# A change to a kernel

A Trainium2 kernel in raw Bass. Each change is traced through the code before it is run; then its result is given, and at the end why.

## The inputs

From the reference program:

~~~python
kernel_name = 'mk_perceiver_d2_seqx_r2_5acb4f'
~~~

The reference program's inputs, by name, type and shape:

~~~text
x: float32 [32, 32, 512]
ctx_1024: float32 [32, 257, 512]
L0_xattn_Wq: float32 [512, 512]
L0_xattn_bq: float32 [512]
L0_xattn_Wk: float32 [512, 512]
L0_xattn_bk: float32 [512]
L0_xattn_Wv: float32 [512, 512]
L0_xattn_bv: float32 [512]
L0_xattn_Wo: float32 [512, 512]
L0_xattn_bo: float32 [512]
L0_attn_Wq: float32 [512, 512]
L0_attn_Wk: float32 [512, 512]
L0_attn_Wv: float32 [512, 512]
L0_attn_gate_w: float32 [512, 512]
L0_attn_gate_b: float32 [512]
L0_attn_p_w: float32 [512, 512]
L0_attn_p_b: float32 [512]
L0_attn_out_w: float32 [512, 512]
L0_attn_out_b: float32 [512]
L0_attn_clock_w: float32 [512, 16]
L0_attn_clock_b: float32 [16]
L0_attn_ln1_g: float32 [512]
L0_attn_ln1_b: float32 [512]
L0_attn_ln2_g: float32 [512]
L0_attn_ln2_b: float32 [512]
L0_attn_mlp_w1: float32 [512, 2048]
L0_attn_mlp_b1: float32 [2048]
L0_attn_mlp_w2: float32 [2048, 512]
L0_attn_mlp_b2: float32 [512]
L0_ffn_Wg: float32 [512, 2048]
L0_ffn_bg: float32 [2048]
L0_ffn_Wu: float32 [512, 2048]
L0_ffn_bu: float32 [2048]
L0_ffn_Wd: float32 [2048, 512]
L0_ffn_bd: float32 [512]
L0_ffn_Wq: float32 [512, 512]
L0_ffn_keys: float32 [4, 64, 2, 64]
L0_ffn_down_embed: float32 [2048, 512]
L0_ffn_up_embed: float32 [2048, 512]
L1_xattn_ln_g: float32 [512]
L1_xattn_ln_b: float32 [512]
L1_xattn_Wq: float32 [512, 1024]
L1_xattn_Wkv: float32 [512, 2048]
L1_xattn_Wm: float32 [512, 1024]
L1_xattn_Wo: float32 [1024, 512]
L1_xattn_bo: float32 [512]
L1_attn_A: float32 [128]
L1_attn_Wb: float32 [512, 128]
L1_attn_bb: float32 [128]
L1_attn_Wc: float32 [128, 512]
L1_attn_bc: float32 [512]
L1_attn_Wd: float32 [512, 512]
L1_attn_bd: float32 [512]
L1_attn_Wdelta: float32 [512, 128]
L1_attn_bdelta: float32 [128]
L1_ffn_fast_b: float32 [16, 16]
L1_ffn_w_fc: float32 [2048, 512]
L1_ffn_w_proj: float32 [512, 2048]
L1_ffn_u: float32 [2048, 16]
L1_ffn_v: float32 [16, 512]
L1_ffn_gate: float32 []
~~~

## The kernel

This version passes the check below. Parts that the changes do not touch are left out, as marked.

~~~python
import numpy as np
import concourse.bass as bass
from concourse import mybir
from contextlib import ExitStack
B, L, D = 32, 32, 512
N = B * L
M = 257
KT_ = D // 128
TT = N // 128
C2 = N // 512
F = 2048
NQ = F // 512
# ... lines 13 to 59 left out
TABLE_AT, at = {}, 0
# ... lines 61 to 69 left out
COLUMN_AT, at = {}, 0
# ... lines 71 to 74 left out
def perceiver(nc, dram, out):
# ... lines 76 to 81 left out
    with ctx:
        def sb(name, shape, dt=f32):
            return ctx.enter_context(nc.sbuf_tensor(name, shape, dt))
        def sem(name):
            return ctx.enter_context(nc.semaphore(name))
# ... lines 87 to 106 left out
        value_turn = sb("value_turn", [128, 4, 4, 256])
# ... lines 108 to 121 left out
        with ExitStack() as until_last:
            def part(name, shape):
                return until_last.enter_context(nc.sbuf_tensor(name, shape, f32r))
            y_low = part("y_low", [128, 4, N])
            y_high = part("y_high", [128, 4, N])
            hid_high, hid_low = part("hid_high", [128, 4, N]), part("hid_low", [128, 4, N])
            over(2 * 2048)
            piece_high = part("piece_high", [128, PIECES, 4, 128])
            piece_low = part("piece_low", [128, PIECES, 4, 128])
            xn_high, xn_low = part("xn_high", [128, 4, N]), part("xn_low", [128, 4, N])
# ... lines 132 to 157 left out
                return until_last.enter_context(nc.sbuf_tensor(name, shape, f32r))
            over(4096)
            late_high = rounded_part("late_high", [128, 2, 4, 512])
            lq_high, lk_high = rounded_part("lq_high", [128, 4, N]), rounded_part("lk_high", [128, 4, N])
            first_low = rounded_part("first_low", [128, 4, 4, 512])
            ctx_high = rounded_part("ctx_high", [128, 4, N])
            over(4608)
            lq_low, lk_low = rounded_part("lq_low", [128, 4, N]), rounded_part("lk_low", [128, 4, N])
            first_high = rounded_part("first_high", [128, 2, 4, 512])
        with ExitStack() as until_last:
            def small_ints(name, shape):
                return until_last.enter_context(nc.sbuf_tensor(name, shape, mybir.dt.bfloat16))
            over(28672 + 10240)
            rank_eq, count_eq = small_ints("rank_eq", [128, 256, 8]), small_ints("count_eq", [128, 128, 8])
            iota8, rank8 = small_ints("iota8", [128, 64, 8]), small_ints("rank8", [128, 1, 8])
            keys8, counts8 = small_ints("keys8", [128, 2 * PH, 8]), small_ints("counts8", [128, PH, 8])
        rank_eq, count_eq, iota8, rank8, keys8, counts8 = (x[:, :, :] for x in (rank_eq, count_eq, iota8, rank8, keys8, counts8))
        with ExitStack() as until_last:
            over(28672 + 4608)
            count_tab = small_ints("count_tab", [128, TT, NQ * 4 * PH * 2])
            over(1024)
            rank_tab = small_ints("rank_tab", [128, TT, PH * NKEYS * 2])
            over(16912 - 8192)
            chosen = small_ints("chosen", [128, 2048])
        Yh, Yl = sb("Yh", [128, 4, N], f32r), sb("Yl", [128, 4, N], f32r)
        dp_high, dp_low = [dp_high_even, dp_high_odd], [dp_low_even, dp_low_odd]
        Hh, Hl = sb("Hh", [128, 4, N], f32r), sb("Hl", [128, 4, N], f32r)
        tern_up, tern_down = sb("tern_up", [128, 2, 4, 512], f32r), sb("tern_down", [128, 16, 512], f32r)
        def region(spec, base=R, limit=RN):
            got, at = {}, 0
            for name, shape in spec:
                n = int(np.prod(shape))
                ap = base[:, at:at + n]
                if len(shape) == 2:
                    ap = ap.rearrange("p (a b) -> p a b", a=shape[0])
                elif len(shape) == 3:
                    ap = ap.rearrange("p (a b c) -> p a b c", a=shape[0], b=shape[1])
                got[name] = ap
                at += n
            assert at <= limit, (at, limit)
            return got
        banks = [ctx.enter_context(nc.psum_tensor(f"bank{i}", [128, 512], f32)) for i in range(8)]
        act_bank_full, act_bank_free = sem("act_bank_full"), sem("act_bank_free")
        dve_bank_full, dve_bank_free = sem("dve_bank_full"), sem("dve_bank_free")
        slot_full = [sem(f"slot_full{i}") for i in range(6)]
        spilled = [sem(f"spilled{i}") for i in range(2)]
        q_full = [sem(f"q_full{i}") for i in range(2)]
# ... lines 205 to 211 stand in the diff
        last_stored = sem("last_stored")
        stage_done = sem("stage_done")
        act_step, dve_step, pool_step = sem("act_step"), sem("dve_step"), sem("pool_step")
        in_consts, in_xT, in_xtm, in_ctx32 = sem("in_consts"), sem("in_xT"), sem("in_xtm"), sem("in_ctx32")
        in_small = sem("in_small")
        xn_tile = sem("xn_tile")
        a_std, a_var = sem("a_std"), sem("a_var")
        cx_ready, top_ready, topexp_ready = sem("cx_ready"), sem("top_ready"), sem("topexp_ready")
        w_ready, w_stored, m_loaded, mt_ready, m_zero = (sem("w_ready"), sem("w_stored"), sem("m_loaded"),
                                                         sem("mt_ready"), sem("m_zero"))
        n_var, n_std = sem("n_var"), sem("n_std")
        out_stored = sem("out_stored")
        S = {n: sem(n) for n in (
            "b_ckln", "b_clock", "b_gsp", "b_gcs", "b_gcp", "b_pdif", "b_pexp", "b_sq", "b_rn", "b_cos",
            "a_khi", "a_qhi", "a_whi", "a_wlo", "a_chi", "a_clo", "a_nm", "a_xn", "a_ahi", "a_ctx", "c_topin", "c_topexp", "c_p", "c_kb", "c_fac", "c_ee", "c_mul", "c_y", "c_wq", "c_simw",
            "w_high", "w_low", "x_high", "x_low", "h_high", "h_low",
            "d_self", "d_zero", "d_max", "d_ct", "d_chi", "d_clo", "d_whi", "d_wlo", "d_last",
            "d_lhi", "d_llo", "d_xhi", "d_xlo", "d_phi", "d_plo",
            "e_a", "e_sp", "e_cum", "e_exp", "e_hh", "e_wd", "e_wdb", "f_abs", "f_rs", "f_round", "f_tern",
            "f_vhi", "f_vlo", "f_yhi", "f_hi", "f_q", "f_lo", "f_zhi", "n_plain")}
        class Units:
            def __init__(self, banks):
                self.banks, self.at, self.n = banks, {}, 0
            def new(self, key):
                assert key not in self.at, key
                self.at[key] = self.n
                self.n += 1
                return self.n - 1
        UA, UV = Units(banks[0:4]), Units(banks[4:8])
        loads, slot_of, load_no, uses = [], {}, {}, [0] * 6
        turn = [0]
        def plan(name, src, slots=None):
            if slots is None:
                s = turn[0] % 6
                turn[0] += 1
            else:
                s = slots
            uses[s] += 1
            slot_of[name], load_no[name] = s, uses[s]
            loads.append((name, s, src))
        def rows4(w, r0=0, c0=0, nc_=512):
            return dram[w][r0:r0 + 512, c0:c0 + nc_].rearrange("(k p) n -> p k n", p=128)
        for n_, w in (("aq", "L0_xattn_Wq"), ("ak", "L0_xattn_Wk"), ("av", "L0_xattn_Wv"), ("ao", "L0_xattn_Wo"),
                      ("bv", "L0_attn_Wv"), ("bq", "L0_attn_Wq"), ("bk", "L0_attn_Wk"), ("bg", "L0_attn_gate_w"),
                      ("bp", "L0_attn_p_w"), ("bo", "L0_attn_out_w")):
            plan(n_, rows4(w))
        pieces, piece_no = [], {}
# ... lines 259 to 324 left out
        RD = region([("vtail", (2, 1024)), ("pt", (4, 512))], base=R2, limit=4096)
        RD["vt"] = Y[:, :, :].rearrange("p b (a n) -> p b a n", a=4)
# ... lines 327 to 330 left out
        two_moved = RD["pt"].rearrange("p (i b) n -> p i (b n)", i=2)
        probs_moved = [two_moved[:, i].rearrange("p (c b n) -> p c b n", c=4, b=2) for i in range(2)]
        prob_turn = [prob_turn, two_moved[:, 1].rearrange("p (j b n) -> p j b n", j=4, b=2)]
        def at_edge(pr):
            return pr in (0, PAIRS - 1)
# ... lines 336 to 401 left out
        def ch(c):
            return slice(512 * c, 512 * c + 512)
        def cs(cc):
            return slice(CT * cc, CT * cc + CT)
        def tl(t):
            return slice(128 * t, 128 * t + 128)
        block = ctx.enter_context(nc.Block())
        @block.tensor
        def _(pe):
# ... lines 411 to 422 left out
            def open_dve(key):
                u = UV.new(key)
                if u >= 4:
                    pe.wait_ge(dve_bank_free, u - 3)
                return UV.banks[u % 4]
            def on_act(key):
                pe.wait_ge(act_bank_free, UA.at[key] + 1)
            def on_dve(key):
                pe.wait_ge(dve_bank_free, UV.at[key] + 1)
# ... lines 432 to 435 left out
            def free_after_dve(name):
                released[name] = (dve_bank_full, UV.n)
# ... lines 438 to 582 left out
            def scores(o):
                heads = [open_act(("s", o, h)) for h in range(4)]
                for i in range(4):
                    for h in range(4):
                        hp = slice(32 * h, 32 * h + 32)
# ... lines 588 to 590 left out
                for tt in range(TT):
# ... lines 592 to 595 left out
                    for i in range(4):
                        tok = slice(128 * tt + 32 * i, 128 * tt + 32 * i + 32)
                        for h in range(4):
                            hp = slice(32 * h, 32 * h + 32)
# ... lines 600 to 611 left out
            def values(o):
                for u in range(4):
# ... lines 614 to 620 left out
                    b = open_dve(("pv", o, u))
                    for t in range(2):
                        tt = 2 * u + t
                        for h in range(4):
                            for i in range(4):
                                r = slice(32 * i, 32 * i + 32)
# ... lines 627 to 629 left out
            def turn(o):
                on_dve(("pv", o, 3))
# ... lines 632 to 705 left out
            def down(name, j, ready, first, then=None):
                for c in range(C2):
                    pe.wait_ge(ready, first + 8 * j + (4 * c + 4 if (name, j) == ("b2", 0) else 7 + c))
                    for o in range(4):
                        b = open_dve((name, j, c, o))
                        split_linear(b, (name, j), o, hid_high, hid_low, c).then_inc(dve_bank_full, 1)
                        if c == C2 - 1:
                            piece_used[piece_no[((name, j), o)]] = (dve_bank_full, UV.n)
# ... lines 714 to 751 left out
            for j in range(NQ):
                for o in range(4):
# ... lines 754 to 759 left out
                    piece_used[piece_no[(("cu", j), o)]] = (dve_bank_full, UV.n)
                down("cd", j, S["h_low"], 32)
            released["pieces"] = (dve_bank_full, UV.n)
# ... lines 763 to 863 left out
            def value_blocks(bb):
                for blk in range(2):
                    for half in range(2):
                        b = open_dve(("vt", bb, blk, half))
                        for o in range(4):
                            last = nc.tensor.transpose(b[:, tl(o)], kts[bb // 2 % 2][:, 4 * half + o, bb % 2, 128 * blk:128 * blk + 128],
                                                       tab("ident"))
                        last.then_inc(dve_bank_full, 1)
            def attention_scores(bb):
                tk = slice(32 * (bb % 2), 32 * (bb % 2) + 32)
                for half in range(2):
                    two = [open_act(("sc", bb, 2 * half + par)) for par in range(2)]
                    for c in range(4):
                        for par in range(2):
                            rows = slice(64 * par, 64 * par + 64)
                            last = mm(two[par][32 * c:32 * c + 32, 0:289], RDx["q"][rows, bb // 2 % 2, 4 * half + c, tk],
                                      batch_keys(bb)[rows, 4 * half + c, :], start=True, stop=True, tile_position=(64 * par, 32 * c))
                            if c == 3:
                                last.then_inc(act_bank_full, 1)
            def out_rows(pr):
                on_dve(("pv", 2 * pr + 1))
                b = open_act(("ot", pr))
                for i in range(2):
                    for half in range(2):
                        last = nc.tensor.transpose(b[:, tl(2 * i + half)], RDx["aot"][:, i, tl(half)], tab("ident"))
                last.then_inc(act_bank_full, 1)
            def prob_blocks(bb):
                on_act(("sc", bb, 3))
                for blk in range(2):
                    b = open_dve(("prT", bb, blk))
                    for g in range(4):
                        last = nc.tensor.transpose(b[:, tl(g)], probs(bb, g, 128 * blk, 128), tab("ident"))
                    last.then_inc(dve_bank_full, 1)
            def prob_tail(pr):
                b = open_dve(("ptail", pr))
                for g in range(4):
                    last = nc.tensor.transpose(b[:, tl(g)], RDa["p"][:, g, 256:384], tab("ident"))
                last.then_inc(dve_bank_full, 1)
            def weighted(bb):
                i = bb % 2
                on_dve(("ptail", bb // 2))
                b = open_dve(("pv", bb))
                def part(lhs, rhs, first, row, stop):
                    for g in range(4):
                        for c in range(4):
                            o, par = 4 * (g // 2) + c, g % 2
                            if row is None:
                                of = rhs[:, 2 * par:2 * par + 2, 32 * o:32 * o + 32]
                            else:
                                of = rhs[:, 128 * o + 64 * par:128 * o + 64 * par + 64].rearrange("p (a n) -> p a n", a=2)
                            last = mm(b[32 * c:32 * c + 32, 64 * g:64 * g + 64].rearrange("p (a n) -> p a n", a=2),
                                      lhs(g, c), of,
                                      start=(first and g == 0), stop=stop, tile_position=(row or 0, 32 * c),
# ... lines 917 to 923 stand in the diff
                if i == 0:
                    pe.wait_ge(tail_full[bb // 2 % 2], 32 * (bb // 4 + 1))
                part(lambda g, c: RDx["ptail"][64 * i:64 * i + 33, 0, 128 * g + 32 * c:128 * g + 32 * c + 32], RD["vtail"][64 * i:64 * i + 33, bb // 2 % 2], False, 64 * i, True
                     ).then_inc(dve_bank_full, 1)
            pe.wait_ge(S["d_wlo"], 1)
            memory(0, range(4))
            pe.wait_ge(S["d_wlo"], 2)
            memory(0, range(4, 7))
            features(3, 1)
            memory(0, range(7, 8))
            pe.wait_ge(S["d_llo"], 1)
            for h in range(2):
                b = open_act(("mrow", h))
                for k in range(4):
                    for i, (c_, w_) in enumerate(((last_high, wmh), (last_low, wmh), (last_high, wml))):
                        last = mm(b[0:32, :], c_[:, k, :], w_[:, h, k, :], start=(k == 0 and i == 0), stop=(k == 3 and i == 2))
                last.then_inc(act_bank_full, 1)
            projections()
            memory(1, EARLY)
            def output(cc):
                for h in range(2):
                    weight(("dw", h))
                for o in range(4):
                    b = open_dve(("dw", cc, o))
                    for k in range(8):
                        last = mm(b[:, 0:CT], W(("dw", k // 4))[:, k % 4, tl(o)], OUT1[:, k, :], start=(k == 0), stop=(k == 7))
                    last.then_inc(dve_bank_full, 1)
            for pr in range(PAIRS):
                b0, b1 = 2 * pr, 2 * pr + 1
                def fill(*units):
                    if pr + 1 < PAIRS:
                        memory(pr + 1, [o for o in units if pr or o not in EARLY])
                on_dve(("mem", pr, 4))
                on_act(("mem", pr, OT1 - 1))
                pe.wait_ge(q_full[pr % 2], 16 * (pr // 2 + 1))
                pe.wait_ge(S["d_self"], pr + 1)
                attention_scores(b0)
                if pr:
                    weighted(b0 - 1)
                if at_edge(pr):
                    value_blocks(b0)
                fill(2, 3)
                attention_scores(b1)
                if at_edge(pr):
                    value_blocks(b1)
                fill(4)
                fill(0, 1)
# ... lines 971 to 975 left out
                if at_edge(pr):
                    prob_blocks(b0)
                fill(5)
                if at_edge(pr):
# ... lines 980 to 1008 left out
            for c in range(C2):
# ... lines 1010 to 1013 left out
                linear(b[:, :], e_delta_b, slice(0, 128), Y, ch(c)).then_inc(act_bank_full, 1)
# ... lines 1015 to 1017 left out
            for c in range(C2):
                b = open_dve(("bb", c))
                linear(b[:, :], e_delta_b, slice(128, 256), Y, ch(c)).then_inc(dve_bank_full, 1)
# ... lines 1021 to 1058 left out
            def f_up_main(j, c, o):
                b = open_act(("ff", j, c, o))
                for k in range(4):
                    for part in (Yh, Yl):
                        mm(b[:, :], block_tern(("ff", j))[:, k, tl(o)], part[:, k, ch(c)], start=(k == 0 and part is Yh), stop=False)
# ... lines 1064 to 1074 left out
            def f_down(j, c):
                pe.wait_ge(S["f_tern"], BLOCKS.index(("fp", j)) + 1)
                pe.wait_ge(S["f_lo"], 8 * j + 4 * c + 4)
                for o in range(4):
                    b = open_dve(("fp", j, c, o))
                    for k in range(4):
                        for part in (Hh, Hl):
                            last = mm(b[:, :], block_tern(("fp", j))[:, k, tl(o)], part[:, k, ch(c)],
                                      start=(k == 0 and part is Hh), stop=(k == 3 and part is Hl))
# ... lines 1084 to 1112 left out
        def _(act):
# ... lines 1114 to 1121 left out
            def vrow(key):
                act.wait_ge(dve_bank_free, UV.at[key] + 1)
            def warm():
                fn(NS["warm"][:, 0, :], tab("eps"), ACT.Sqrt)
            def deviations(l, c):
                tiles = slice(4 * c, 4 * c + 4)
# ... lines 1128 to 1157 left out
            def transformed(name, t):
                if t % 2:
                    u = UV.at[(name, t)]
                    act.wait_ge(dve_bank_full, u + 1)
                    return UV.banks[u % 4]
# ... lines 1163 to 1310 left out
            for j in range(NQ):
                for i, (o, c) in enumerate(b1_order(j)):
# ... lines 1313 to 1323 left out
                    if c == C2 - 1:
                        split_high(piece_no[(("b1", j), o)] + PIECES)
                        if j == 1:
                            act.wait_ge(dve_bank_full, UV.at[("simw", o)] + 1)
                            fn(sim_high[:, o, :], UV.banks[UV.at[("simw", o)] % 4][:, :], ACT.Copy).then_inc(S["c_simw"], 1)
# ... lines 1329 to 1396 left out
            act.wait_ge(dve_bank_full, UV.at[("cd", 3, C2 - 1, 3)] + 1)
# ... lines 1398 to 1400 left out
            for n in range(4, TT * NQ):
# ... lines 1402 to 1406 left out
                elif j < NQ:
                    if j >= 3 and t == 0:
                        act.wait_ge(dve_bank_full, UV.at[("cf", j - 3, TT - 1)] + 1)
# ... lines 1410 to 1412 left out
            act.wait_ge(dve_bank_full, UV.at[("cf", 1, TT - 1)] + 1)
# ... lines 1414 to 1439 left out
            def exponentials(bb):
                for g in range(4):
# ... lines 1442 to 1444 left out
                    if bb >= 2:
                        act.wait_ge(dve_bank_full, UV.at[("ptail", bb // 2 - 1)] + 1)
# ... lines 1447 to 1486 left out
            for pr in range(PAIRS):
# ... lines 1488 to 1494 left out
                if not at_edge(pr):
# ... lines 1496 to 1504 left out
                if not at_edge(pr):
# ... lines 1506 to 1559 left out
            def f_up(j, c, outs=range(4)):
                if j:
                    act.wait_ge(dve_bank_full, UV.at[("fp", j - 1, c, 3)] + 1)
# ... lines 1563 to 1590 left out
        def _(dve):
            end_stage, step = common(dve, dve_step)
            v = nc.vector
            def unit(key):
                u = UV.at[key]
                dve.wait_ge(dve_bank_full, u + 1)
                return UV.banks[u % 4]
            def on_act(key):
                dve.wait_ge(act_bank_free, UA.at[key] + 1)
            def stored(key):
                dve.wait_ge(dve_bank_free, UV.at[key] + 1)
# ... lines 1602 to 1615 left out
            def standardise(l, c, between=None):
                spec = LNS[l]
                tiles = slice(4 * c, 4 * c + 4)
# ... lines 1619 to 1659 left out
            def transformed(name, t):
                return UV.banks[UV.at[(name, t)] % 4] if t % 2 else UA.banks[UA.at[(name, t)] % 4]
# ... lines 1662 to 1716 left out
            dve.wait_ge(dve_bank_free, UV.at["corr"] + 1)
# ... lines 1718 to 1822 left out
            def normalise(o):
                for u in range(4):
                    b = unit(("pv", o, u))[:, 0:264].rearrange("p (x n) -> p x n", n=33)
# ... lines 1826 to 1976 left out
            def spread(j, t):
# ... lines 1978 to 1982 left out
                xs = slice(8 * j, 8 * j + 4)
# ... lines 1984 to 1995 left out
                if n >= 2:
                    dve.wait_ge(dve_bank_full, UV.at[("pt", (n - 2) // TT, (n - 2) % TT)] + 1)
# ... lines 1998 to 2041 left out
                        if (j, c, o) == (NQ - 1, 1, 1):
                            spread(0, 0)
                        if c == C2 - 1:
                            split_low(piece_no[(("cd", j), o)] + PIECES)
            STEPS, LEAD, LAG = TT * NQ, 3, 5
            def from_factors(n):
                j, t = n // TT, n % TT
                if n >= STEPS - 4:
                    b = unit(("cf", j, t))
                    v.tensor_tensor(XT[:, :, tl(t)], b[:, :].rearrange("p (o n) -> p o n", o=4), XT[:, :, tl(t)], ALU.add
                                    ).then_inc(dve_bank_free, 1)
                else:
                    add_to_stream(("cf", j, t), t % 4, t // 4)
            def memory_low(h):
                dve.wait_ge(S["d_whi"], h + 1)
                v.tensor_tensor(wml[:, h], W(("dm", h)), wmh[:, h].bitcast(f32), ALU.subtract).then_inc(S["d_wlo"], 1)
            for n in range(1, STEPS + 1):
                if n < STEPS:
                    spread(n // TT, n % TT)
                if n + LEAD > STEPS:
                    from_factors(2 * n - STEPS - 4)
                weigh((n - 1) // TT, (n - 1) % TT)
                if n + LEAD > STEPS:
                    from_factors(2 * n - STEPS - 3)
                elif n > LAG:
                    from_factors(n - 1 - LAG)
            dve.wait_ge(S["d_lhi"], 1)
            v.tensor_tensor(last_low[:, :, :], last_raw, last_high[:, :, :].bitcast(f32), ALU.subtract).then_inc(S["d_llo"], 1)
            statistics(3, 0)
            standardise(3, 0)
            from_factors(STEPS - 2)
            memory_low(0)
            from_factors(STEPS - 1)
            dve.wait_ge(S["d_chi"], 1)
            v.tensor_tensor(ctl[:, :, :, :], ct_first, cth[:, :, :, :].bitcast(f32), ALU.subtract).then_inc(S["d_clo"], 1)
            end_stage()
            memory_low(1)
            def split_low(pr):
                dve.wait_ge(S["d_chi"], pr + 1)
                v.tensor_tensor(ctl[:, :, :, :], ct, cth[:, :, :, :].bitcast(f32), ALU.subtract
                                ).then_inc(S["d_clo"], 1)
            def d_piece_low(n):
                if n < 4 * len(GROUPS):
                    dve.wait_ge(S["d_phi"], n + 1)
                    v.tensor_tensor(dp_low[n // 4 % 2][:, n % 4], W(GROUPS[n // 4])[:, :, tl(n % 4)],
                                    dp_high[n // 4 % 2][:, n % 4].bitcast(f32), ALU.subtract).then_inc(S["d_plo"], 1)
            def turn_values(pr):
# ... lines 2089 to 2095 stand in the diff
                        v.transpose(value_turn[:, 2 * i + blk].rearrange("p b (o k) -> p b o k", o=8), keys).then_inc(values_turned, 1)
            def turn_probs(bb):
                pr, i = bb // 2, bb % 2
                on_act(("sc", bb, 3))
                if pr > 1:
                    dve.wait_ge(probs_spilled[i], 16 * (pr - 1))
                for blk in range(2):
                    of = RDa["p"][:, :, 353 * i + 128 * blk:353 * i + 128 * blk + 128]
                    v.transpose(prob_turn[i][:, :, blk, :].rearrange("p j (g q) -> p j g q", g=4),
                                of.rearrange("p g (j k) -> p j g k", j=4)).then_inc(probs_turned[i], 1)
            def values(bb):
                for blk in range(2):
                    for half in range(2):
                        b = unit(("vt", bb, blk, half))
                        v.tensor_copy(RD["vt"][:, 2 * (bb % 2) + blk, :, 128 * half:128 * half + 128].rearrange("p a (o n) -> p o a n", o=4),
                                      b[:, :].rearrange("p (o a n) -> p o a n", o=4, a=4)).then_inc(dve_bank_free, 1)
            def maxima(bb):
                for half in range(2):
                    x = 16 + 4 * (bb % 2) + 2 * half
                    for par in range(2):
                        u = UA.at[("sc", bb, 2 * half + par)]
                        dve.wait_ge(act_bank_full, u + 1)
                        last = v.reduce_max(small[:, x + par:x + par + 1], UA.banks[u % 4][:, 0:289], AX.X)
                    step(last)
                    v.tensor_scalar(small[:, x:x + 2], small[:, x:x + 2], -HD1 ** -0.5, None, ALU.mult).then_inc(S["d_max"], 1)
            def memory(pr, units=(2, 3)):
                for o in units:
                    b = unit(("mem", pr, o))
                    if pr == 1:
                        dve.wait_ge(spilled[0], stored_groups(len(GROUPS)))
                        dve.wait_ge(last_stored, 16)
                    v.tensor_copy(kts[pr % 2][:, o, :, 0:256], b[:, :].rearrange("p (i m) -> p i m", i=2)).then_inc(dve_bank_free, 1)
            def weighted(bb):
                b, i = unit(("pv", bb)), bb % 2
                v.tensor_tensor(RDx["aot"][:, i, :].rearrange("p (g d) -> p g d", g=4),
                                b[:, 0:256].rearrange("p (g d) -> p g d", g=4),
                                small[:, 24 + 4 * i:28 + 4 * i].unsqueeze(2).to_broadcast([128, 4, 64]), ALU.mult
                                ).then_inc(dve_bank_free, 1)
            def output(cc):
                for o in range(4):
                    x = XT[:, o, cs(cc)]
                    v.scalar_tensor_tensor(x, unit(("dw", cc, o))[:, 0:CT], col("L1_xattn_bo", o), x, ALU.add, ALU.add
                                           ).then_inc(dve_bank_free, 1)
            second_half(3)
            for n in range(4):
                d_piece_low(n)
            memory(0, BY_DVE)
            for c in range(C2):
                dve.wait_ge(S["d_xhi"], c + 1)
                v.tensor_tensor(dx_low[:, :, ch(c)], XN[:, :, ch(c)], dx_high[:, :, ch(c)].bitcast(f32), ALU.subtract
                                ).then_inc(S["d_xlo"], 1)
            for n in range(4, 4 * len(GROUPS)):
                d_piece_low(n)
                if n == 7:
                    split_low(1)
            memory(1)
            for pr in range(PAIRS):
                b0, b1 = 2 * pr, 2 * pr + 1
                maxima(b0)
                if pr:
# ... lines 2156 to 2162 stand in the diff
                    values(b0)
                else:
                    turn_values(pr)
                    memory(pr + 1)
                maxima(b1)
                if at_edge(pr):
                    values(b1)
                else:
                    turn_probs(b0)
                if pr + 1 < PAIRS:
                    memory(pr + 1, (4,))
                if not at_edge(pr):
                    turn_probs(b1)
                if pr and pr % (CB // 2) == 0:
                    output(pr // (CB // 2) - 1)
                for bb in (b0, b1) if at_edge(pr) else ():
                    for blk in range(2):
                        v.tensor_copy(probs_moved[bb % 2][:, :, blk, :].rearrange("p c (g q) -> p g c q", g=4),
                                      unit(("prT", bb, blk))[:, :].rearrange("p (g c q) -> p g c q", g=4, c=4)).then_inc(dve_bank_free, 1)
                v.tensor_copy(RDx["ptail"][:, 0, :], unit(("ptail", pr))[:, :]).then_inc(dve_bank_free, 1)
                if pr + 2 < PAIRS:
                    split_low(pr + 2)
                elif pr == PAIRS - 1:
                    statistics(4, 0)
                on_act(("sc", b1, 3))
                if pr:
                    dve.wait_ge(act_bank_full, UA.at[("ot", pr - 1)] + 1)
                step(v.reciprocal(small[:, 24:32], small[:, 24:32]))
                weighted(b0)
                if pr == PAIRS - 1:
                    standardise(4, 0, lambda: weighted(b1))
            output(NCH - 1)
            dve.wait_ge(S["f_abs"], 2 * PAIRS)
            sums, sc, rs = SCALE["sums"], SCALE["s"][:, 0, :], SCALE["rs"][:, 0, :]
            step(v.tensor_reduce(SCALE["total"][:, 0, :], sums[:, 1, :].rearrange("p (o k) -> p o k", k=4), AX.X, ALU.add))
            v.tensor_scalar(sc[:, 0:16], sums[:, 0, :], 1.0 / D, 1e-5, ALU.mult, ALU.max)
            step(v.tensor_scalar(sc[:, 16:20], SCALE["total"][:, 0, :], 1.0 / F, 1e-5, ALU.mult, ALU.max))
            v.reciprocal(rs, sc).then_inc(S["f_rs"], 1)
            end_stage()
            def rounded(n, row, after=None):
                w = block_raw(BLOCKS[n])
                dve.wait_ge(raw_full[n], 16)
                step(v.tensor_tensor(w, w, row.unsqueeze(1).to_broadcast([128, 4, 512]), ALU.mult))
                if after is not None:
                    after()
                v.tensor_scalar(w, w, 1.5 * 2.0 ** 23, -1.5 * 2.0 ** 23, ALU.add, ALU.add).then_inc(S["f_round"], 1)
            def rounded_up(n, j):
                row = unit(("rs", j))
                def factors():
                    at_ = slice(512 * j, 512 * j + 512)
# ... lines 2213 to 2245 left out
            dve.wait_ge(dve_bank_free, UV.at[("bb", C2 - 1)] + 1)
# ... lines 2247 to 2286 left out
                                           ).then_inc(dve_bank_free, 1)
            low_rank(0)
            f_low(0, 0, (0,))
            inputs_low(1)
            f_low(0, 0, (1, 2, 3))
            low_rank(1)
            for j in range(NQ):
                if j:
                    f_low(j, 0)
                f_low(j, 1)
                f_add(j, 0)
                if j == 0:
                    rounded(4, proj_row)
                    rounded_up(5, 2)
                elif j == 1:
                    rounded_up(6, 3)
                    rounded(7, proj_row)
                f_add(j, 1)
            end_stage()
        @block.gpsimd
        def _(pool):
            end_stage, step = common(pool, pool_step)
            g = nc.gpsimd
            g.memset(RA["m"], 0.0).then_inc(m_zero, 1)
            pool.wait_ge(in_consts, 32)
            end_stage()
            end_stage()
            end_stage()
            pool.wait_ge(dve_bank_full, UV.at[("cu", NQ - 1, 3, C2 - 1)] + 1)
            pool.wait_ge(S["h_low"], 32 + 8 * NQ)
            for c in range(C2):
                for k in range(4):
                    g.tensor_tensor(Y[:, k, ch(c)], y_high[:, k, ch(c)].bitcast(f32), y_low[:, k, ch(c)].bitcast(f32), ALU.add
                                    ).then_inc(S["c_y"], 1)
            end_stage()
            pool.wait_ge(act_bank_full, UA.at[("dq", 1, 3, C2 - 1)] + 1)
            g.memset(RDa["p"], 0.0).then_inc(S["d_zero"], 1)
            pool.wait_ge(act_bank_free, UA.at["m256"] + 1)
            for pr in range(PAIRS):
                pool.wait_ge(k_full[pr % 2], 16 * (pr // 2 + 1))
                if pr == 1:
                    pool.wait_ge(spilled[0], stored_groups(len(GROUPS)))
                    pool.wait_ge(last_stored, 16)
                elif pr >= 2:
                    pool.wait_ge(act_bank_full, UA.at[("sc", 2 * (pr - 2) + 1, 3)] + 1)
                last_key = RDm["m256"][:, :, 2 * pr:2 * pr + 2].unsqueeze(3)
                own = kts[pr % 2].rearrange("p o i m -> p o (i m)")[:, :, 256:322].rearrange("p o (i m) -> p o i m", i=2)
# ... lines 2334 to 2339 stand in the diff
                pool.wait_ge(S["f_hi"], n + 1)
                g.tensor_tensor(RF["r"][:, n % 4, :], RF["r"][:, n % 4, :], RF["r"][:, n % 4, :], ALU.mult).then_inc(S["f_q"], 1)
            end_stage()
        @block.sync
        def _(sp):
            slot_last = {}
            def load(i):
                name, s_, src = loads[i]
                if s_ in slot_last:
                    sem_, val = released[slot_last[s_]]
                    sp.wait_ge(sem_, val)
                dst = arena[:, s_, :, :]
                if src.shape[2] != 512:
                    dst = dst[:, :, 0:src.shape[2]]
                sp.dma_start(dst, src).then_inc(slot_full[s_], 16)
                slot_last[s_] = name
            sp.dma_start(ctm, dram["ctx32"]).then_inc(in_ctx32, 16)
            sp.dma_start(consts[:, :], dram["tables"]).then_inc(in_consts, 16)
            sp.dma_start(cols[:, :], dram["columns"]).then_inc(in_consts, 16)
            sp.dma_start(xtm, dram["x_tokens"]).then_inc(in_xtm, 16)
            for i in range(2):
                sp.dma_start(RA["bias"][:, i, :], dram["first_bias"][i:i + 1, :].to_broadcast([128, D])).then_inc(in_small, 16)
            load(0)
            load(1)
            sp.wait_ge(dve_bank_full, UV.at[("ldk", TT - 1)] + 1)
            sp.wait_ge(act_bank_full, UA.at[("ldk", TT - 2)] + 1)
            sp.dma_start(ctxT32[:, :, :], dram["ctx32T"]).then_inc(S["a_ctx"], 16)
            load(2)
            load(3)
            sp.dma_start(XT[:, :, :], dram["xT"].rearrange("(k p) n -> p k n", p=128)).then_inc(in_xT, 16)
            sp.wait_ge(w_ready, 1)
            scratch = dram["scratch"]
            sp.dma_start(scratch.rearrange("b (r j) -> b r j", j=64),
                         RA["w2"][0:32].rearrange("p a b -> p (a b)").unsqueeze(1).to_broadcast([32, 32, 64])
                         ).then_inc(w_stored, 16)
            sp.wait_ge(w_stored, 16)
            sp.wait_ge(m_zero, 1)
            skew = scratch[:, 32:2048].rearrange("b (l s) -> b l s", s=63)[:, :, 0:32].rearrange("(t b) l m -> b l t m", b=4)
            for b4 in range(4):
                sp.dma_start(RA["m"][32 * b4:32 * b4 + 32, :, 32 * b4:32 * b4 + 32], skew[b4]).then_inc(m_loaded, 16)
            load(6)
            load(7)
            sp.wait_ge(act_bank_full, UA.at[("av", TT - 1)] + 1)
            load(5)
            load(8)
            load(4)
            sp.dma_start(RB["cw"], dram["L0_attn_clock_w"].rearrange("(k p) n -> p k n", p=128)).then_inc(in_small, 16)
# ... lines 2387 to 2407 left out
            def load_pair(pr):
                if pr >= 2:
                    sp.wait_ge(S["d_self"], pr - 1)
                    sp.wait_ge(dve_bank_full, UV.at[("pv", 2 * (pr - 2) + 1)] + 1)
                sp.dma_start(RDa["k"][:, pr % 2].rearrange("p (g o) t -> p g (o t)", g=2), spill[0:2, pr].rearrange("g p n -> p g n")
                             ).then_inc(k_full[pr % 2], 16)
                for i in range(2):
                    sp.dma_start(RD["vtail"][64 * i:64 * i + 33, pr % 2], value_rows[2 * pr + i]).then_inc(tail_full[pr % 2], 16)
# ... lines 2416 to 2427 left out
            at_ = D_FIRST + 4
            for g_, name in enumerate(GROUPS):
                load(at_ + g_)
                w, half = name
                if g_ == 0:
                    sp.wait_ge(act_bank_free, UA.at[("mrow", 1)] + 1)
                    sp.dma_start(value_rows[:, 0, :], last_rows[0:32, :]).then_inc(last_stored, 16)
                sp.wait_ge(act_bank_free, UA.at[(w, half, 3, C2 - 1)] + 1)
                if w == "dv":
                    by_quarter = value_rows.rearrange("(t b) m n -> b m t n", b=4)
                    for b4 in range(4):
                        sp.dma_start(by_quarter[b4, 1:33, :, 512 * half:512 * half + 512], stage_rows[g_ % 2][32 * b4:32 * b4 + 32]
                                     ).then_inc(spilled[g_ % 2], 16)
                else:
                    sp.dma_start(spill[g_].rearrange("b p n -> p b n"), stage_out[g_ % 2].rearrange("p b o t -> p b (o t)")
                                 ).then_inc(spilled[g_ % 2], 16)
            for i in range(2):
                sp.wait_ge(spilled[i], stored_groups(len(GROUPS) + i))
            sp.wait_ge(last_stored, 16)
            sp.wait_ge(S["d_plo"], 4 * len(GROUPS))
            sp.wait_ge(act_bank_full, UA.at[("dq", 1, 3, C2 - 1)] + 1)
            load_pair(0)
            def load_sums(n):
                if n >= 2:
                    sp.wait_ge(S["f_abs"], n - 1)
                i = n % 16
                src = dram["w_fc"][128 * i:128 * i + 128, :] if n < 16 else \
                    dram["w_proj"][128 * (i // 4):128 * (i // 4) + 128, 512 * (i % 4):512 * (i % 4) + 512]
                sp.dma_start(sum_in[n % 2], src).then_inc(sums_full[n % 2], 16)
            def load_block(n):
                kind, j = BLOCKS[n]
                src = rows4("w_fcT", 0, 512 * j) if kind == "ff" else rows4("w_projT", 512 * j)
                sp.dma_start(block_raw(BLOCKS[n]), src).then_inc(raw_full[n], 16)
            def move_values(pr):
                def spill_probs(i):
                    sp.wait_ge(probs_turned[i], 2 * pr)
                    if pr > 1:
                        sp.wait_ge(probs_full[i], 64 * (pr - 1))
                    sp.dma_start(dram["probs"][i].rearrange("c k j n -> (c k) (j n)"), prob_turn[i].rearrange("p j b n -> p (j b n)")
                                 ).then_inc(probs_spilled[i], 16)
                sp.wait_ge(values_turned, 4 * pr)
                sp.wait_ge(dve_bank_full, UV.at[("pv", 2 * pr - 1)] + 1)
                for a in range(4):
                    if a == 2:
                        spill_probs(0)
                    if a == 3:
                        sp.wait_ge(probs_spilled[0], 16 * pr)
# ... lines 2475 to 2481 stand in the diff
                if pr + 2 < PAIRS:
                    sp.wait_ge(S["d_clo"], pr + 2)
                    load_ct(pr + 2, ct)
                if pr + 1 < PAIRS:
                    load_pair(pr + 1)
                if not at_edge(pr):
                    move_values(pr)
                load_sums(2 * pr)
                load_sums(2 * pr + 1)
            sp.wait_ge(act_bank_full, UA.at[("mem", PAIRS - 1, OT1 - 1)] + 1)
            sp.wait_ge(dve_bank_full, UV.at[("mem", PAIRS - 1, 4)] + 1)
            sp.dma_start(e_delta_b, dram["L1_delta_b"].rearrange("(k p) n -> p k n", p=128)).then_inc(S["e_wdb"], 16)
            load_block(1)
            sp.dma_start(e_d, rows4("L1_attn_Wd")).then_inc(S["e_wd"], 16)
            for n in (2, 4, 7):
                load_block(n)
            sp.wait_ge(stage_done, 4 * 5)
            load_block(0)
            sp.dma_start(u_raw[0:LR, :], dram["uT"]).then_inc(in_small, 16)
            sp.dma_start(RE["wc"][:, 0, :], dram["L1_attn_Wc"]).then_inc(in_small, 16)
            sp.dma_start(vT, dram["vT"].rearrange("(k p) n -> p k n", p=128)).then_inc(in_small, 16)
            sp.dma_start(FB, dram["fast_bT"]).then_inc(in_small, 16)
            for n in (3, 5, 6):
                load_block(n)
            rows_out = out.rearrange("(k p) n -> p k n", p=128)
            for c in range(C2):
                for o in range(4):
                    sp.wait_ge(dve_bank_free, UV.at[("fp", NQ - 1, c, o)] + 1)
                    sp.dma_start(rows_out[:, o, ch(c)], XT[:, o, ch(c)]).then_inc(out_stored, 16)
            sp.wait_ge(out_stored, 16 * 4 * C2)
_PLAIN = ["L0_xattn_Wq", "L0_xattn_Wk", "L0_xattn_Wv", "L0_xattn_Wo", "L0_attn_Wq", "L0_attn_Wk", "L0_attn_Wv",
          "L0_attn_gate_w", "L0_attn_p_w", "L0_attn_out_w", "L0_attn_clock_w", "L0_attn_mlp_w1", "L0_attn_mlp_w2",
          "L0_ffn_Wg", "L0_ffn_Wu", "L0_ffn_Wd", "L1_xattn_Wq", "L1_xattn_Wkv",
          "L1_xattn_Wm", "L1_xattn_Wo", "L1_attn_Wc", "L1_attn_Wd"]
def layouts(inputs):
    a = {k: np.ascontiguousarray(v) for k, v in inputs.items()}
    got = {k: a[k] for k in _PLAIN}
    x = a["x"].reshape(N, D)
    got["x_tokens"] = np.ascontiguousarray(x.reshape(TT, 128, D).transpose(1, 0, 2))
    got["xT"] = np.ascontiguousarray(x.T)
    heads = a["ctx_1024"][:, 0:L, :].reshape(N, D)
    got["ctx32"] = np.ascontiguousarray(heads.reshape(TT, 128, D).transpose(1, 0, 2))
    got["ctx32T"] = np.ascontiguousarray(heads.T.reshape(4, 128, N).transpose(1, 0, 2))
    got["ctxT"] = np.ascontiguousarray(a["ctx_1024"].reshape(B * M, D).T)
    got["ctx_lastT"] = np.ascontiguousarray(a["ctx_1024"][:, M - 1, :].T)
    got["tables"] = np.concatenate([TABLES[k] for k in TABLES], axis=1)
    columns = np.zeros((128, COLUMN_COLS), np.float32)
# ... lines 2529 to 2542 left out
    for part in range(2):
        for h in range(4):
            o = 64 * (h % 2)
            kb[o:o + 64, 2 * part + h // 2, o:o + 64] = keys[h, :, part, :].T
# ... lines 2547 to 2578 left out
~~~

## The check

Each version is built for the chip and then run in the instruction-level simulator with its race detector on. The run must end, and the outputs must be finite and agree with the reference within bounds. A version can fail by a data race, a semaphore race, a deadlock, NaN or inf, wrong values, a read of memory that it has not written, or a refusal by the build. The simulator fills memory that was never written with NaN and refuses most reads of bytes that still belong to an earlier tile.

## Change 1, to the kernel above

~~~diff
--- before.py
+++ after.py
@@ -205,7 +205,7 @@
         raw_full = [sem(f"raw_full{i}") for i in range(8)]
         sums_full = [sem(f"sums_full{i}") for i in range(2)]
         tail_full = [sem(f"tail_full{i}") for i in range(2)]
-        values_turned, values_full = sem("values_turned"), sem("values_full")
+        values_turned, values_full, values_kept = sem("values_turned"), sem("values_full"), sem("values_kept")
         probs_turned, probs_spilled, probs_full = ([sem(f"{n_}{i}") for i in range(2)]
                                                    for n_ in ("probs_turned", "probs_spilled", "probs_full"))
         k_full = [sem(f"k_full{i}") for i in range(2)]
@@ -917,7 +917,8 @@
                                       skip_group_check=True)
                     return last
                 if not at_edge(bb // 2):
-                    pe.wait_ge(values_full, 256 * (bb // 2))
+                    pe.wait_ge(values_full, 192 * (bb // 2))
+                    pe.wait_ge(values_kept, 4 * (bb // 2))
                     pe.wait_ge(probs_full[i], 64 * (bb // 2))
                 for blk in range(2):
                     part(lambda g, c: probs_moved[i][:, c, blk, 32 * g:32 * g + 32], RD["vt"][:, 2 * i + blk], blk == 0, None, False)
@@ -2089,7 +2090,8 @@
                 on_act(("mem", pr, OT1 - 1))
                 stored(("mem", pr, 4))
                 if pr > 1:
-                    dve.wait_ge(values_full, 256 * (pr - 1))
+                    dve.wait_ge(values_full, 192 * (pr - 1))
+                    dve.wait_ge(values_kept, 4 * (pr - 1))
                 for i in range(2):
                     for blk in range(2):
                         keys = kts[pr % 2][:, :, i, 128 * blk:128 * blk + 128].rearrange("p o (b k) -> p b o k", b=4)
@@ -2156,7 +2158,8 @@
                     weighted(b0 - 1)
                 if at_edge(pr):
                     if pr:
-                        dve.wait_ge(values_full, 256 * (pr - 1))
+                        dve.wait_ge(values_full, 192 * (pr - 1))
+                        dve.wait_ge(values_kept, 4 * (pr - 1))
                         dve.wait_ge(dve_bank_full, UV.at[("pv", 2 * pr - 1)] + 1)
                     else:
                         dve.wait_ge(act_bank_full, UA.at[("dq", 1, 3, C2 - 1)] + 1)
@@ -2334,6 +2337,14 @@
                 g.tensor_copy(own[:, :, :, 0:1], last_key)
                 g.tensor_copy(own[:, :, :, 1:33], RDa["k"][:, pr % 2].rearrange("p o (i t) -> p o i t", i=2)
                               ).then_inc(S["d_self"], 1)
+                if not at_edge(pr):
+                    pool.wait_ge(S["d_self"], pr + 1)
+                    pool.wait_ge(values_turned, 4 * pr)
+                    pool.wait_ge(dve_bank_full, UV.at[("pv", 2 * pr - 1)] + 1)
+                    for a in range(4):
+                        part = slice(32 * a, 32 * a + 32)
+                        g.tensor_copy(RD["vt"][part, :, a, :], value_turn[part, :, a, :]).then_inc(values_kept, 1)
+                    pool.wait_ge(values_kept, 4 * pr)
             end_stage()
             end_stage()
             for n in range(8 * NQ):
@@ -2475,7 +2486,7 @@
                         for j in range(4):
                             sp.dma_start(probs_moved[0][32 * j:32 * j + 32].rearrange("p c b n -> p c (b n)"),
                                          dram["probs"][0][:, :, j, :].rearrange("c k n -> k c n")).then_inc(probs_full[0], 16)
-                    for b in range(4):
+                    for b in [b for b in range(4) if b != a]:
                         sp.dma_start(RD["vt"][32 * b:32 * b + 32, :, a, :], value_turn[32 * a:32 * a + 32, :, b, :]
                                      ).then_inc(values_full, 16)
             for pr in range(PAIRS):
~~~

### Trace

1. Hunks in order.
   - Semaphores: adds `values_kept`.
   - PE `weighted`: the `values_full` target goes from 256 to 192 per pair, and a `values_kept` wait of 4 per pair is added.
   - DVE `turn_values`: the same pair of targets, with factor `pr - 1`.
   - DVE edge branch before `values(b0)`: the same targets, with factor `pr - 1`.
   - Pool pair loop: for inner pairs, four `g.tensor_copy` from `value_turn` to `RD["vt"]`, with three waits before and one after.
   - SP `move_values`: the inner loop over `b` skips `b == a`.

2. Is the one extra semaphore affordable? The printed ones come to 60 outside `S` (4 bank, 6 slot, 2 spilled, 2 q, 8 raw, 2 sums, 2 tail, 2 values, 6 probs, 2 k, 24 others) and about 70 in `S`, so near 130. The Trainium skill gives 256 per NeuronCore, of which some are reserved. Left-out lines may hold some more, but the printed total leaves room.

3. Do the moved bytes match? The DMA writes `RD["vt"][32 * b:32 * b + 32, :, a, :]` from `value_turn[32 * a:32 * a + 32, :, b, :]`. With `b == a` both sides become partitions 32a..32a+31, index a in dim 2. Pool writes `RD["vt"][part, :, a, :]` from `value_turn[part, :, a, :]` with `part = slice(32 * a, 32 * a + 32)`. For a = 0, 2, 3 these are partitions 0-31, 64-95, 96-127, the same on both sides. Each operand is 32 x 4 x 256. `RD["vt"]` is `Y` seen as `p b a n` with n = 256, and `value_turn` is `[128, 4, 4, 256]`, so the shapes agree. The 12 DMAs and 4 copies together cover all 16 blocks once, without overlap.

4. Are the operands legal on Pool? Both are SBUF, start at a multiple of 32 partitions and change no partition, so every Q7 core stays in its own 16 partitions. Pool already writes `Y` with `g.tensor_tensor(Y[:, k, ch(c)], ...)`. `value_turn` is made by `sb` with the default `f32`. The SP queue moves `value_turn` into `RD["vt"]` as well, and a DMA from there cannot cast, so the dtypes are equal and the copy changes no value. `part` is a local slice in the Pool function; it hides nothing used there in the printed lines.

5. Counts. `at_edge` is true for `pr` 0 and `PAIRS - 1`. With two batches a pair and B = 32, PAIRS is taken as 16, so inner pairs are 1..14. Each issues 4 x 3 DMAs at 16, which is 192, and 4 copies.
   - Pair 1: totals 192 and 4; PE in `weighted(2)` waits for 192 and 4.
   - Pair 7: totals 1344 and 28; PE waits for 192*7 and 4*7.
   - Pair 14: totals 2688 and 56; the last pair's DVE branch, with `pr - 1` = 14, waits for 2688 and 56.
   - `turn_values(2)` waits for 192 and 4, which is all of pair 1.
   
   All reachable and exact. No printed wait still uses 256.

6. Can `values_full` be met by increments of the wrong pair? Pair pr's DMAs follow `sp.wait_ge(dve_bank_full, UV.at[("pv", 2 * pr - 1)] + 1)`. That unit is `weighted(2 * pr - 1)`, and PE issues it only after its own wait for 192 * (pr - 1) when pair pr - 1 is inner. So the earlier pair's DMAs have all landed before the next pair's begin, and a full count cannot mix pairs. For `values_kept`, Pool ends each pair with `pool.wait_ge(values_kept, 4 * pr)`, so the pairs are separate there too.

7. Read of `value_turn` by Pool: written in time? `turn_values` increments `values_turned` by one in each of 2 x 2 transposes, 4 a pair. Pool waits for `4 * pr`. Pair pr + 1 cannot contribute early, since its `turn_values` first waits for `values_kept` at `4 * pr`. Overwrite: that same wait holds the next transposes until Pool's reads have completed, and the `values_full` wait covers the DMA reads. Closed.

8. Write of `RD["vt"]` by Pool against PE's reads of the previous pair: the last reader is `weighted(2 * pr - 1)`. Pool waits on `dve_bank_full` for `("pv", 2 * pr - 1)`, which the last matmul of that unit increments. The Trainium skill states that MATMULs complete in program order, so earlier reads are finished. For pr = 1 the earlier writer is DVE's `values(0)` and `values(1)`. PE's `weighted` begins with `on_dve(("ptail", bb // 2))`, whose DVE copy stands after those writes, and Pool's wait on pv 1 follows it. At pr = 15 DVE waits for 56 and for pv 29 before `values`. In between, PE's reads of pair pr wait for `values_kept` at `4 * pr`. Closed.

9. Does Pool's new blocking form a cycle? In pair pr Pool increments `d_self` to pr + 1 before its new waits. The `pool.wait_ge(S["d_self"], pr + 1)` is met by its own copy just above.
   - It next needs `values_turned` 4 * pr. DVE reaches `turn_values(pr)` after `maxima(b0)` and `weighted(b0 - 1)`; these need the scores of b0, for which `d_self` is already set. `turn_values` also needs memory units of pair pr, which PE waits for before scoring, and pair pr - 1's kept count, already given.
   - It also needs pv 2 * pr - 1, issued by PE right after `attention_scores(b0)`. That depends on pair pr - 1's values and probs, not on this Pool iteration.
   - Only then can PE's `weighted(2 * pr)` pass its kept wait.
   
   No edge returns.

10. Does delaying Pool's next `own` write hurt? PE needs `d_self` at pr + 2 only at the start of pair pr + 1. SP's `load_pair(pr + 1)` waits for `d_self` at pr, given long before; `load_pair(pr + 2)` waits for pr + 1, which comes before the new waits. SP's `move_values` waits on nothing from Pool. Closed. Later Pool work after `end_stage()` comes after pair 14's copies, whose waits are all met within pair 14.

11. Neighbours on Pool: before the four copies stand two copies into `own`, which touch `kts`, not `value_turn` or `Y`, and the `d_self` wait orders them anyway. The four copies touch distinct quadrants, so no core reads another's fresh bytes. Port contention with VectorE costs time only. The ACT lines for the pair loop are left out, including those that carry the second half of the probabilities; the SP loops alone supplied all 256 old increments, so no sender of `values_full` is unseen. An unseen wait on it cannot be excluded, but nothing printed suggests one.

12. Weighing: no fault was met. The riskiest new access is Pool's write into `RD["vt"]` while PE still reads the previous pair, and `pool.wait_ge(dve_bank_full, UV.at[("pv", 2 * pr - 1)] + 1)` closes it; the reuse of `value_turn` is closed by DVE's `values_kept` wait. The forecast is a pass.

Verdict before the run: it passes the check (chance of passing: 88 in 100).

### Result

The version passed the check. It also gave the right result on a Trainium2 chip.

## Why change 1 passed

A near version failed with a data race:

~~~text
RaceCondition: Serialization hazard (Pool instruction with Q7 core 0 reading SBUF partitions 32-47 then Pool instruction with Q7 core 2 reading SBUF partitions 32-47): the earlier instruction is Pool instruction #21 and engine Pool is only synchronized with Pool instructions through #19 when the current instruction issues; two Q7 cores both reading, or both writing, the same 16 SBUF partitions at the same time can corrupt data and hang the Pool engine (seen on trn2 hardware). Make the Pool engine wait for the earlier instruction's completion before it issues the current one.
Earlier instruction:
[cut]
~~~

From that version to this one:

~~~diff
--- before.py
+++ after.py
@@ -2339,4 +2339,5 @@
                               ).then_inc(S["d_self"], 1)
                 if not at_edge(pr):
+                    pool.wait_ge(S["d_self"], pr + 1)
                     pool.wait_ge(values_turned, 4 * pr)
                     pool.wait_ge(dve_bank_full, UV.at[("pv", 2 * pr - 1)] + 1)
@@ -2344,4 +2345,5 @@
                         part = slice(32 * a, 32 * a + 32)
                         g.tensor_copy(RD["vt"][part, :, a, :], value_turn[part, :, a, :]).then_inc(values_kept, 1)
+                    pool.wait_ge(values_kept, 4 * pr)
             end_stage()
             end_stage()
~~~

The four new Pool copies start at partitions 0, 32, 64 and 96. The Q7 cores are counted from the operand's start partition, so partitions 32-47 belong to core 2 in a Pool instruction that starts at 0 and to core 0 in the copy with `a = 1`. Consecutive Pool instructions do not hold the cores back from one another, so two cores can be on the same 16 partitions at once.

Two waits were added, and the second is the one that removes the reported fault. `pool.wait_ge(S["d_self"], pr + 1)` lets the second `own` copy, which covers all partitions and carries the `d_self` increment, complete before the shifted copies start. `pool.wait_ge(values_kept, 4 * pr)` lets the shifted copies complete before the next pair's `own` copies.

The near version lacks exactly these two lines. Its message names a core 0 read followed by a core 2 read of partitions 32-47: by the core numbers, a copy with `a = 1` and then a full-width `own` copy, the order that the `values_kept` wait closes. The `d_self` wait states the opposite order, which the near version already had: PE issues `("pv", 2 * pr - 1)` only after `pe.wait_ge(S["d_self"], pr + 1)`, so Pool's wait on that unit already covers the `own` copies. The message fits this, since "through #19" ends two instructions before the copy with `a = 1`, at the second `own` copy. The four copies themselves lie on disjoint 32-partition blocks and need no wait between them. The rule comes from the message; the skill page supports the lack of a barrier between cores.

The cross-engine order also holds: Pool waits for `values_turned` and for `("pv", 2 * pr - 1)`, and PE and DVE wait for both counts.

The trace in hindsight. The forecast was right, but the trace missed the riskiest place: Pool against Pool. Step 4 is false: "so every Q7 core stays in its own 16 partitions". The copy with `a = 1` puts core 0 on partitions 32-47, which core 2 serves in a copy starting at 0. Step 11 saw that "the `d_self` wait orders them anyway" but gave byte overlap as the concern. That wait also orders only the `own` copies before the shifted ones, not the next pair's `own` copies after them. Step 6 used the closing `values_kept` wait only to separate counts. Step 9 is false where it says that pv 2 * pr - 1 depends "not on this Pool iteration": PE issues it after its wait for `d_self` at pr + 1, which this iteration gives; no cycle follows, because that increment comes before the new waits. Step 12 is false in naming "Pool's write into `RD["vt"]`" as the riskiest access; the near version failed on the Q7 cores. The counts 192 and 4 a pair, 2688 and 56 at pair 14, recount correctly. PAIRS as 16 is inferred. Steps 2 and 11 rested partly on left-out lines; the pass settles those doubts for the simulator.

To carry over. When Pool instructions with different start partitions are mixed, work out which Q7 core serves each 16 partitions in each, and check for a completion wait on both sides of every change of start, loop wrap included.
